# A change to a kernel

A Trainium2 kernel in Tile for eight cores. Each change is traced through the code before it is run; then its result is given, and at the end why.

## The inputs

From the reference program:

~~~python
kernel_name = 'mk_seq_postln_d1_jaxref_r8_15bff9'
_drawn_inputs = setup_float32
def setup_float32(seed: int=0):
    np.random.seed(seed)
    _w = jnp.asarray
    def _L0_attn_setup():
        import jax, jax.numpy as jnp
        import numpy as np
        B, S, E, H = (2, 256, 128, 16)
        D = E // H
        key = jax.random.key(0)
        k1, k2, k3 = jax.random.split(key, 3)
        x = jax.random.normal(k1, (B, S, E), dtype=jnp.float32)
        lim_qkv = np.sqrt(6.0 / (E + 3 * E)).astype(np.float32)
        lim_out = np.sqrt(6.0 / (E + E)).astype(np.float32)
        w_qkv = jax.random.uniform(k2, (E, 3 * E), jnp.float32, -lim_qkv, lim_qkv)
        w_out = jax.random.uniform(k3, (E, E), jnp.float32, -lim_out, lim_out)
        return {'x': x, 'w_qkv': w_qkv, 'w_out': w_out}
    _L0_attn_in = _L0_attn_setup()
    def _L0_ffn_setup():
        import jax, jax.numpy as jnp
        import numpy as np
        B, S = (4, 256)
        D_MODEL, D_FF, N_EXPERTS, TOP_K = (128, 512, 8, 2)
        T = B * S
        CAPACITY_FACTOR, MIN_CAP = (1.25, 4)
        CAP = max(int(CAPACITY_FACTOR * (T * TOP_K / N_EXPERTS)), MIN_CAP)
        key = jax.random.key(0)
        ks = jax.random.split(key, 6)
        def w(k, shape, fan):
            return jax.random.normal(k, shape, jnp.float32) * fan ** (-0.5)
        return {'x': jax.random.normal(ks[0], (B, S, D_MODEL), jnp.float32), 'Wr': w(ks[1], (D_MODEL, N_EXPERTS), D_MODEL), 'W1': w(ks[2], (N_EXPERTS, D_MODEL, D_FF), D_MODEL), 'b1': jnp.zeros((N_EXPERTS, D_FF), jnp.float32), 'W2': w(ks[3], (N_EXPERTS, D_FF, D_MODEL), D_FF), 'b2': jnp.zeros((N_EXPERTS, D_MODEL), jnp.float32), 'fw1': w(ks[4], (D_MODEL, D_FF), D_MODEL), 'fb1': jnp.zeros((D_FF,), jnp.float32), 'fw2': w(ks[5], (D_FF, D_MODEL), D_FF), 'fb2': jnp.zeros((D_MODEL,), jnp.float32)}
    _L0_ffn_in = _L0_ffn_setup()
    _d = {'L0_attn_x': _L0_attn_in['x'], 'L0_attn_w_qkv': _L0_attn_in['w_qkv'], 'L0_attn_w_out': _L0_attn_in['w_out'], 'L0_ffn_Wr': _L0_ffn_in['Wr'], 'L0_ffn_W1': _L0_ffn_in['W1'], 'L0_ffn_b1': _L0_ffn_in['b1'], 'L0_ffn_W2': _L0_ffn_in['W2'], 'L0_ffn_b2': _L0_ffn_in['b2'], 'L0_ffn_fw1': _L0_ffn_in['fw1'], 'L0_ffn_fb1': _L0_ffn_in['fb1'], 'L0_ffn_fw2': _L0_ffn_in['fw2'], 'L0_ffn_fb2': _L0_ffn_in['fb2']}
    _x0 = _d['L0_attn_x']
    _d['L0_attn_x'] = jax.random.normal(jax.random.fold_in(jax.random.key(0), 1), (16, 512, 128), dtype=_x0.dtype)
    del _x0
    return _d
def setup_float32(seed=0):
    import zlib
    import numpy as np
    out = dict(_drawn_inputs(seed))
    spreads = {'L0_ffn_b1': (0.0, 0.46),
     'L0_ffn_b2': (0.0, 0.316),
     'L0_ffn_fb1': (0.0, 0.1),
     'L0_ffn_fb2': (0.0, 0.1)}
    factors = {}
    for name, (base, spread) in spreads.items():
        noise = np.random.default_rng([zlib.crc32(name.encode()), seed]).standard_normal(out[name].shape)
        drawn = base * np.exp(spread * noise) if base else spread * noise
        out[name] = jnp.asarray(drawn.astype(out[name].dtype))
    for name, factor in factors.items():
        out[name] = (out[name] * factor).astype(out[name].dtype)
    return out
def setup_inputs():
    return {k: jnp.asarray(v).astype(jnp.bfloat16) for k, v in setup_float32(0).items()}
~~~

## The kernel

This version passes the check below.

~~~python
import numpy as np
import ml_dtypes
from concourse import bass, mybir
from concourse.libnrt import (
    TRN2_NUM_CORES_PER_NODE,
    PhysicalAddress,
    get_dma_mask_from_physical,
    logical_to_physical_core_id,
)
F32 = mybir.dt.float32
BF = mybir.dt.bfloat16
I32 = mybir.dt.int32
ACTF = mybir.ActivationFunctionType
OP = mybir.AluOpType
AX = mybir.AxisListType
POOL = mybir.EngineType.Pool
H, D, E, S, F = 16, 8, 128, 512, 512
GROUPS = [list(range(8))]
def input_shard_spec():
    return {}
CAP = 320
NS = 324
BIG = 16384.0
CBW, CFW = 768 + NS + 128, 20
PW = 545
KEEP = 96
SAFE = 64.0
BURST = 8
FORCE_OFF = False
SCALE = float(1.0 / np.sqrt(np.float32(8.0)))
def _consts():
    ident = np.eye(128)
    onesw = np.zeros((128, 4, 32))
    for i in range(4):
        onesw[:, i, 8 * i : 8 * i + 8] = 1.0
    kk, mm = np.meshgrid(np.arange(128), np.arange(128), indexing="ij")
    after = (kk > mm).astype(float)
    before = (kk < mm).astype(float)
    iota = np.broadcast_to(np.arange(NS) - 160.0, (128, NS))
    cb = np.concatenate(
        [ident, onesw.reshape(128, 128), after, before, BIG * ident, np.ones((128, 128)), iota, (kk // 8 == mm // 8)], axis=1
    ).astype(ml_dtypes.bfloat16)
    p = np.arange(128)
    cf = np.zeros((128, 20), np.float32)
    for i in range(4):
        cf[:, i] = ((p % 32) // 8 == i)
    cf[:, 4:12] = np.arange(8)
    cf[:, 12:20] = 384.0 * np.arange(8) - BIG - 1.0
    return cb, cf
def slow_path(nc, tc, ins, out, cb_d, cf_d):
    x_d = ins["L0_attn_x"]
    with tc.sbuf_pool(name="s_c", bufs=1) as cp, tc.sbuf_pool(name="s_w", bufs=2) as wk, tc.psum_pool(
        name="s_p", bufs=1
    ) as pm, tc.psum_pool(name="s_q", bufs=2) as pq:
        def const(shape, dtype, name, src):
            t = cp.tile(shape, dtype, name="s_" + name)
            nc.sync.dma_start(out=t[:], in_=src)
            return t
        cb = const([128, CBW], BF, "cb", cb_d[:, :])
        cf = const([128, CFW], F32, "cf", cf_d[:, :])
        wqkv = const([128, 384], BF, "wqkv", ins["L0_attn_w_qkv"][:, :])
        wo = const([128, 128], BF, "wo", ins["L0_attn_w_out"][:, :])
        wr = const([128, 8], BF, "wr", ins["L0_ffn_Wr"][:, :])
        w1 = cp.tile([128, 9, 512], BF, name="s_w1")
        w2 = cp.tile([128, 9, 4, 128], BF, name="s_w2")
        b1 = cp.tile([128, 9, 4], BF, name="s_b1")
        b2 = cp.tile([1, 9, 128], BF, name="s_b2")
        for e in range(9):
            a, b_, c_, d_ = (
                (ins["L0_ffn_W1"][e, :, :], ins["L0_ffn_b1"][e, :], ins["L0_ffn_W2"][e, :, :], ins["L0_ffn_b2"][e, :])
                if e < 8
                else (ins["L0_ffn_fw1"][:, :], ins["L0_ffn_fb1"][:], ins["L0_ffn_fw2"][:, :], ins["L0_ffn_fb2"][:])
            )
            nc.sync.dma_start(out=w1[:, e, :], in_=a)
            nc.sync.dma_start(out=b1[:, e, :], in_=b_.rearrange("(c p) -> p c", p=128))
            nc.sync.dma_start(out=w2[:, e, :, :], in_=c_.rearrange("(c p) d -> p c d", p=128))
            nc.sync.dma_start(out=b2[:, e, :], in_=d_.rearrange("(o d) -> o d", o=1))
        b1f = cp.tile([128, 9, 4], F32, name="s_b1f")
        nc.vector.tensor_copy(b1f[:], b1[:])
        ident, before, ones, bigid = cb[:, 0:128], cb[:, 384:512], cb[:, 640:768], cb[:, 512:640]
        ones_row = cb[0:1, 640:768]
        cs = cp.tile([128, 8], F32, name="s_cs")
        csp = pm.tile([128, 8], F32, tag="s_small", name="s_csp")
        nc.tensor.matmul(csp[:], ones, wr[:], start=True, stop=True)
        nc.vector.tensor_copy(cs[:], csp[:])
        wop = pm.tile([128, 128], BF, tag="s_tr", name="s_wop")
        nc.tensor.transpose(wop[:], wo[:], ident)
        woT = cp.tile([128, 128], BF, name="s_woT")
        nc.vector.tensor_copy(woT[:], wop[:])
        wwp = pm.tile([128, 8], F32, tag="s_small", name="s_wwp")
        nc.tensor.matmul(wwp[:], woT[:], wr[:], start=True, stop=True)
        wowr = cp.tile([128, 8], BF, name="s_wowr")
        nc.vector.tensor_copy(wowr[:], wwp[:])
        carry = cp.tile([128, 8], F32, name="s_carry")
        nc.vector.memset(carry[:], 0.0)
        xT = cp.tile([128, 512], BF, name="s_xT")
        kT = cp.tile([128, 512], BF, name="s_kT")
        V = cp.tile([128, 4, 128], BF, name="s_V")
        def norm(z, o):
            st = wk.tile([128, 6], F32, tag="s_st", name="s_st")
            mv = wk.tile([128, 2], F32, tag="s_mv", name="s_mv")
            rs = wk.tile([128, 1], F32, tag="s_rs", name="s_rs")
            nc.vector.bn_stats(st[:], z)
            nc.vector.bn_aggr(mv[:], st[:])
            nc.vector.tensor_scalar(rs[:], mv[:, 1:2], 1e-5, None, op0=OP.add)
            nc.scalar.activation(rs[:], rs[:], ACTF.Sqrt)
            nc.vector.reciprocal(rs[:], rs[:])
            nc.vector.tensor_scalar(o, z, mv[:, 0:1], rs[:], op0=OP.subtract, op1=OP.mult)
            return mv, rs
        with tc.For_i(0, 16, 1) as b:
            xb = wk.tile([128, 4, 128], BF, tag="s_xb", name="s_xb")
            nc.sync.dma_start(out=xb[:], in_=x_d[bass.ds(b, 1), :, :].rearrange("o (c p) e -> p (o c) e", p=128))
            tp = pq.tile([128, 4, 128], BF, tag="s_t4", name="s_xtp")
            for c in range(4):
                nc.tensor.transpose(tp[:, c, :], xb[:, c, :], ident)
            nc.vector.tensor_copy(xT[:], tp[:].rearrange("p c d -> p (c d)"))
            kp = pq.tile([128, 512], F32, tag="s_big", name="s_kp")
            nc.tensor.matmul(kp[:], wqkv[:, 128:256], xT[:], start=True, stop=True)
            nc.vector.tensor_copy(kT[:], kp[:])
            vp = pq.tile([128, 4, 128], F32, tag="s_big", name="s_vp")
            for c in range(4):
                nc.tensor.matmul(vp[:, c, :], xT[:, c * 128 : (c + 1) * 128], wqkv[:, 256:384], start=True, stop=True)
            nc.vector.tensor_copy(V[:], vp[:])
            with tc.For_i(0, 4, 1) as q:
                rows = bass.ds(q * 128, 128)
                xq = wk.tile([128, 128], BF, tag="s_xq", name="s_xq")
                nc.sync.dma_start(out=xq[:], in_=x_d[bass.ds(b, 1), rows, :].rearrange("o p e -> p (o e)"))
                tr = pm.tile([128, 128], BF, tag="s_tr", name="s_xqp")
                nc.tensor.transpose(tr[:], xq[:], ident)
                xqT = wk.tile([128, 128], BF, tag="s_xqT", name="s_xqT")
                nc.vector.tensor_copy(xqT[:], tr[:])
                qp = pm.tile([128, 128], F32, tag="s_acc", name="s_qp")
                nc.tensor.matmul(qp[:], wqkv[:, 0:128], xqT[:], start=True, stop=True)
                qm = wk.tile([128, 4, 128], BF, tag="s_qm", name="s_qm")
                for i in range(4):
                    nc.vector.tensor_scalar(qm[:, i, :], qp[:], cf[:, i : i + 1], None, op0=OP.mult)
                on = wk.tile([128, 128], BF, tag="s_on", name="s_on")
                for h in range(16):
                    g, i = h // 4, h % 4
                    sc = pq.tile([128, 512], F32, tag="s_big", name="s_sc")
                    nc.tensor.matmul(
                        sc[:], qm[32 * g : 32 * g + 32, i, :], kT[32 * g : 32 * g + 32, :], start=True, stop=True
                    )
                    mx = wk.tile([128, 1], F32, tag="s_mx", name="s_mx")
                    nc.vector.tensor_reduce(mx[:], sc[:], axis=AX.X, op=OP.max)
                    nc.vector.tensor_scalar(mx[:], mx[:], -SCALE, None, op0=OP.mult)
                    p = wk.tile([128, 4, 128], BF, tag="s_pr", name="s_pr")
                    sm = wk.tile([128, 1], F32, tag="s_sm", name="s_sm")
                    nc.scalar.activation(
                        p[:].rearrange("p c t -> p (c t)"), sc[:], ACTF.Exp, bias=mx[:], scale=SCALE, accum_out=sm[:]
                    )
                    nc.vector.reciprocal(sm[:], sm[:])
                    tp2 = pq.tile([128, 4, 128], BF, tag="s_t4", name="s_ptp")
                    for c in range(4):
                        nc.tensor.transpose(tp2[:, c, :], p[:, c, :], ident)
                    pT = wk.tile([128, 4, 128], BF, tag="s_pT", name="s_pT")
                    nc.vector.tensor_copy(pT[:], tp2[:])
                    av = pm.tile([128, 8], F32, tag="s_small", name="s_av")
                    for c in range(4):
                        nc.tensor.matmul(av[:], pT[:, c, :], V[:, c, 8 * h : 8 * h + 8], start=c == 0, stop=c == 3)
                    nc.vector.tensor_scalar(on[:, 8 * h : 8 * h + 8], av[:], sm[:], None, op0=OP.mult)
                tr2 = pm.tile([128, 128], BF, tag="s_tr", name="s_onp")
                nc.tensor.transpose(tr2[:], on[:], ident)
                onT = wk.tile([128, 128], BF, tag="s_onT", name="s_onT")
                nc.vector.tensor_copy(onT[:], tr2[:])
                z = pm.tile([128, 128], F32, tag="s_acc", name="s_z")
                nc.tensor.matmul(z[:], xqT[:], ident, start=True, stop=False)
                nc.tensor.matmul(z[:], onT[:], wo[:], start=False, stop=True)
                x1 = wk.tile([128, 128], BF, tag="s_x1", name="s_x1")
                mv, rs = norm(z[:], x1[:])
                lg = pm.tile([128, 8], F32, tag="s_small", name="s_lg")
                nc.tensor.matmul(lg[:], xqT[:], wr[:], start=True, stop=False)
                nc.tensor.matmul(lg[:], onT[:], wowr[:], start=False, stop=True)
                L = wk.tile([128, 8], F32, tag="s_L", name="s_L")
                t8 = wk.tile([128, 8], F32, tag="s_t8", name="s_t8")
                nc.vector.tensor_scalar(t8[:], cs[:], mv[:, 0:1], None, op0=OP.mult)
                nc.vector.tensor_tensor(L[:], lg[:], t8[:], op=OP.subtract)
                nc.vector.tensor_scalar(L[:], L[:], rs[:], None, op0=OP.mult)
                m8 = wk.tile([128, 8], F32, tag="s_m8", name="s_m8")
                i8 = wk.tile([128, 8], mybir.dt.uint32, tag="s_i8", name="s_i8")
                i8f = wk.tile([128, 8], F32, tag="s_i8f", name="s_i8f")
                nc.vector.max(m8[:], L[:])
                nc.vector.max_index(i8[:], m8[:], L[:])
                nc.vector.tensor_copy(i8f[:], i8[:])
                ex = wk.tile([128, 8], F32, tag="s_ex", name="s_ex")
                nc.vector.tensor_scalar(t8[:], m8[:], m8[:, 0:1], None, op0=OP.subtract)
                Z = wk.tile([128, 2], F32, tag="s_Z", name="s_Z")
                nc.scalar.activation(ex[:], t8[:], ACTF.Exp, accum_out=Z[:, 0:1])
                nc.vector.tensor_tensor(Z[:, 1:2], ex[:, 0:1], ex[:, 1:2], op=OP.add)
                nc.vector.tensor_scalar(Z[:, 0:1], Z[:, 0:1], 1e-9, None, op0=OP.mult)
                nc.vector.tensor_tensor(Z[:, 0:1], Z[:, 0:1], Z[:, 1:2], op=OP.max)
                nc.vector.reciprocal(Z[:, 0:1], Z[:, 0:1])
                nc.vector.tensor_scalar(ex[:], ex[:], Z[:, 0:1], None, op0=OP.mult)
                oh = wk.tile([128, 2, 8], F32, tag="s_oh", name="s_oh")
                W = wk.tile([128, 9], F32, tag="s_W", name="s_W")
                for u in range(2):
                    nc.vector.tensor_scalar(oh[:, u, :], cf[:, 4:12], i8f[:, u : u + 1], None, op0=OP.is_equal)
                A = wk.tile([128, 8], BF, tag="s_A", name="s_A")
                nc.vector.tensor_tensor(A[:], oh[:, 0, :], oh[:, 1, :], op=OP.add)
                nc.vector.tensor_scalar(W[:, 0:8], oh[:, 0, :], ex[:, 0:1], None, op0=OP.mult)
                nc.vector.scalar_tensor_tensor(W[:, 0:8], oh[:, 1, :], ex[:, 1:2], W[:, 0:8], op0=OP.mult, op1=OP.add)
                nfb = wk.tile([128, 1], F32, tag="s_nfb", name="s_nfb")
                nc.vector.memset(nfb[:], 1.0)
                for e in range(8):
                    E_ = wk.tile([128, 1], BF, tag="s_E", name="s_E")
                    nc.vector.tensor_tensor(E_[:], A[:, e : e + 1], nfb[:], op=OP.mult)
                    rk = pm.tile([128, 2], F32, tag="s_small", name="s_rk")
                    nc.tensor.matmul(rk[:, 0:1], bigid, E_[:], start=True, stop=False)
                    nc.tensor.matmul(rk[:, 0:1], before, E_[:], start=False, stop=False)
                    nc.tensor.matmul(rk[:, 0:1], ident, E_[:], start=False, stop=True)
                    nc.tensor.matmul(rk[:, 1:2], ones, E_[:], start=True, stop=True)
                    le = wk.tile([128, 1], F32, tag="s_le", name="s_le")
                    nc.vector.tensor_scalar(
                        le[:], rk[:, 0:1], carry[:, e : e + 1], BIG + CAP, op0=OP.add, op1=OP.is_le
                    )
                    nc.vector.tensor_tensor(nfb[:], nfb[:], le[:], op=OP.mult)
                    nc.vector.tensor_tensor(carry[:, e : e + 1], carry[:, e : e + 1], rk[:, 1:2], op=OP.add)
                nc.vector.tensor_scalar(W[:, 0:8], W[:, 0:8], nfb[:], None, op0=OP.mult)
                nc.vector.tensor_scalar(W[:, 8:9], nfb[:], -1.0, 1.0, op0=OP.mult, op1=OP.add)
                tr3 = pm.tile([128, 128], BF, tag="s_tr", name="s_x1p")
                nc.tensor.transpose(tr3[:], x1[:], ident)
                x1T = wk.tile([128, 128], BF, tag="s_x1T", name="s_x1T")
                nc.vector.tensor_copy(x1T[:], tr3[:])
                acc = wk.tile([128, 128], F32, tag="s_accs", name="s_accs")
                nc.vector.tensor_copy(acc[:], x1[:])
                for e in range(9):
                    hp = pq.tile([128, 4, 128], F32, tag="s_big", name="s_hp")
                    hT = wk.tile([128, 4, 128], BF, tag="s_hT", name="s_hT")
                    for f in range(4):
                        nc.tensor.matmul(hp[:, f, :], w1[:, e, f * 128 : (f + 1) * 128], x1T[:], start=True, stop=True)
                        nc.scalar.activation(hT[:, f, :], hp[:, f, :], ACTF.Gelu, bias=b1f[:, e, f : f + 1])
                    yp = pm.tile([128, 128], F32, tag="s_acc", name="s_yp")
                    nc.tensor.matmul(yp[:], ones_row, b2[:, e, :], start=True, stop=False)
                    for f in range(4):
                        nc.tensor.matmul(yp[:], hT[:, f, :], w2[:, e, f, :], start=False, stop=f == 3)
                    nc.vector.scalar_tensor_tensor(
                        acc[:], yp[:], W[:, e : e + 1], acc[:], op0=OP.mult, op1=OP.add
                    )
                o = wk.tile([128, 128], BF, tag="s_o", name="s_o")
                norm(acc[:], o[:])
                nc.sync.dma_start(out=out[bass.ds(b, 1), rows, :].rearrange("o p e -> p (o e)"), in_=o[:])
def kernel(tc, ins, outs):
    nc = tc.nc
    out = outs[0]
    cb_np, cf_np = _consts()
    cb_d = nc.inline_tensor(cb_np, name="cb")
    cf_d = nc.inline_tensor(cf_np, name="cf")
    table = nc.dram_tensor("ytable", (1024, 384), BF)
    with tc.sbuf_pool(name="flag", bufs=1) as fp:
        flag = fp.tile([1, 1], I32, name="flag")
        with tc.manual_schedule(engines={mybir.EngineType.Activation, mybir.EngineType.PE}):
            fast_path(nc, tc, ins, out, cb_d, cf_d, table, flag)
        if not FORCE_OFF:
            go = nc.values_load(flag[:], min_val=0, max_val=1)
            with tc.If(go > 0):
                slow_path(nc, tc, ins, out, cb_d, cf_d)
def bc(ap, axis, n):
    dims = [tuple(d) for d in ap.ap]
    dims.insert(axis, (0, n))
    return bass.AP(ap.tensor, ap.offset, dims)
def to_rank0(arm):
    first = arm.logical - arm.logical % 8
    phys = [logical_to_physical_core_id(first + r, arm.node_id_4, trn_type="TRN2") for r in range(8)]
    return PhysicalAddress.from_phys(phys[0]).pnc, [get_dma_mask_from_physical(s, phys[0]) for s in phys]
def fast_path(nc, tc, ins, out, cb_d, cf_d, table, flag):
    with tc.sbuf_pool(name="const", bufs=1) as cp, tc.sbuf_pool(name="sm", bufs=3) as sm, tc.sbuf_pool(
        name="work", bufs=2
    ) as wk, tc.sbuf_pool(name="pp", bufs=5) as pp, tc.psum_pool(name="sc", bufs=2) as scp, tc.psum_pool(
        name="av", bufs=2
    ) as avp, tc.psum_pool(name="ms", bufs=2) as msp:
        evT = cp.tile([36, 8, 128], BF, name="evT")
        every = cp.tile([128, 8, 512], BF, name="every")
        gath = [cp.tile([128, 8, 512], BF, name=f"gath{b}") for b in range(2)]
        with tc.collective(
            replica_groups=GROUPS, shared_outs=[evT[:], every[:], table[:, :], gath[0][:], gath[1][:]], sems=7
        ) as cc:
            run(nc, tc, ins, out, cb_d, cf_d, table, flag, cp, sm, wk, pp, scp, avp, msp, cc, evT, every, gath)
def run(nc, tc, ins, out, cb_d, cf_d, table, flag, cp, sm, wk, pp, scp, avp, msp, cc, evT, every, gath):
    pid = nc.sync.partition_id()
    x_sb = [cp.tile([128, 4, 128], BF, name=f"x{b}") for b in range(2)]
    nc.sync.dma_start(
        out=x_sb[0][:], in_=ins["L0_attn_x"][bass.ds(pid, 1), :, :].rearrange("o (p c) e -> p (o c) e", c=4)
    )
    cb = cp.tile([128, CBW], BF, name="cbt")
    nc.scalar.dma_start(out=cb[:, 0:256], in_=cb_d[:, 0:256])
    wqkv = cp.tile([128, 384], BF, name="wqkv")
    nc.scalar.dma_start(out=wqkv[:], in_=ins["L0_attn_w_qkv"][:, :])
    cf = cp.tile([128, CFW], F32, name="cft")
    nc.scalar.dma_start(out=cf[:], in_=cf_d[:, :])
    def load(shape, name, src):
        t = cp.tile(shape, BF, name=name)
        nc.sync.dma_start(out=t[:], in_=src)
        return t
    nc.sync.dma_start(
        out=x_sb[1][:], in_=ins["L0_attn_x"][bass.ds(pid + 8, 1), :, :].rearrange("o (p c) e -> p (o c) e", c=4)
    )
    nc.sync.dma_start(out=cb[:, 256:CBW], in_=cb_d[:, 256:CBW])
    wo = cp.tile([128, 128], BF, name="wo")
    for c in range(4):
        rows = ins["L0_attn_w_out"][:, :].rearrange(
            "(g1 g0 i1 i0 d) m -> g0 i0 g1 i1 d m", g1=2, g0=2, i1=2, i0=2
        )[c // 2, c % 2]
        for g1 in range(2):
            nc.sync.dma_start(out=wo[32 * c + 16 * g1 : 32 * c + 16 * g1 + 16, :], in_=rows[g1])
    wr = load([128, 8], "wr", ins["L0_ffn_Wr"][:, :])
    fw1 = load([128, 512], "fw1", ins["L0_ffn_fw1"][:, :])
    fw2 = load([128, 4, 128], "fw2", ins["L0_ffn_fw2"][:, :].rearrange("(c p) d -> p c d", p=128))
    fb1 = load([128, 4], "fb1", ins["L0_ffn_fb1"][:].rearrange("(c p) -> p c", p=128))
    fb2 = load([1, 128], "fb2", ins["L0_ffn_fb2"][:].rearrange("(o d) -> o d", o=1))
    own = bass.ds(pid, 1)
    W1 = load([128, 512], "W1", ins["L0_ffn_W1"][own, :, :].rearrange("o p f -> p (o f)"))
    W2 = load([128, 4, 128], "W2", ins["L0_ffn_W2"][own, :, :].rearrange("o (c p) d -> p (o c) d", p=128))
    b1 = load([128, 4], "b1", ins["L0_ffn_b1"][own, :].rearrange("o (c p) -> p (o c)", p=128))
    b2 = load([1, 128], "b2", ins["L0_ffn_b2"][own, :])
    pidv = nc.vector.partition_id()
    ident = cb[:, 0:128]
    onesw = cb[:, 128:256].rearrange("p (i c) -> p i c", i=4)
    after, before, bigid = cb[:, 256:384], cb[:, 384:512], cb[:, 512:640]
    ones = cb[:, 640:768]
    ones_row = cb[0:1, 640:768]
    iota = cb[:, 768 : 768 + NS]
    hsum = cb[:, 768 + NS : 896 + NS]
    eidx, ebase = cf[:, 4:12], cf[:, 12:20]
    wsrc = cp.tile([128, 512], BF, name="wsrc")
    nc.vector.memset(wsrc[:], 0.0)
    zw = cp.tile([128, 32], BF, name="zw")
    nc.vector.memset(zw[:], 0.0)
    zw = zw[:]
    vw = []
    for b in range(2):
        t = cp.tile([128, 4, 512], BF, name=f"vw{b}")
        nc.gpsimd.memset(t[:], 0.0)
        vw.append(t)
    heads = {}
    def head(b):
        ps = msp.tile([128, 512], BF, tag="ms", name=f"xtp{b}")
        for c in range(4):
            nc.tensor.transpose(ps[:, c * 128 : (c + 1) * 128], x_sb[b][:, c, :], ident)
        xT = cp.tile([128, 512], BF, name=f"xT{b}")
        nc.vector.tensor_copy(xT[:], ps[:])
        yield 1
        psk = msp.tile([128, 512], F32, tag="ms", name=f"kp{b}")
        nc.tensor.matmul(psk[:], wqkv[:, 128:256], xT[:], start=True, stop=True)
        psq = msp.tile([128, 512], F32, tag="ms", name=f"qp{b}")
        nc.tensor.matmul(psq[:], wqkv[:, 0:128], xT[:], start=True, stop=True)
        kT = cp.tile([128, 512], BF, name=f"kT{b}")
        if b == 0:
            nc.scalar.copy(kT[:], psk[:])
        else:
            nc.vector.tensor_copy(kT[:], psk[:])
        yield 2
        qT = cp.tile([128, 512], BF, name=f"qT{b}")
        nc.vector.tensor_copy(qT[:], psq[:])
        qm = cp.tile([128, 4, 512], BF, name=f"qm{b}")
        for i in range(4):
            nc.vector.tensor_scalar(qm[:, i, :], qT[:], cf[:, i : i + 1], None, op0=OP.mult)
        psv = msp.tile([128, 4, 2, 64], F32, tag="ms", name=f"vp{b}")
        wv = wqkv[:, 256:384].rearrange("k (g1 g0 i1 x) -> k g1 i1 g0 x", g1=2, g0=2, i1=2)
        for c in range(4):
            for g1 in range(2):
                nc.tensor.matmul(
                    psv[:, c, g1, :], xT[:, c * 128 : (c + 1) * 128], wv[:, g1], start=True, stop=True
                )
        for c in range(4):
            v = vw[b][:, c, :]
            va = bass.AP(v.tensor, v.offset, [v.ap[0], (136, 4), (32, 4), (1, 8)])
            nc.vector.tensor_copy(va, psv[:, c, :, :].rearrange("p g (m k d) -> p (g m) k d", m=2, d=8))
        ab = sm.tile([128, 2], F32, tag="ab", name="ab")
        nc.vector.tensor_reduce(ab[:, 0:1], qT[:], axis=AX.X, op=OP.max, apply_absolute_value=True)
        nc.vector.tensor_reduce(ab[:, 1:2], kT[:], axis=AX.X, op=OP.max, apply_absolute_value=True)
        nc.vector.tensor_tensor(bnd[:, b : b + 1], ab[:, 0:1], ab[:, 1:2], op=OP.mult)
        heads[b] = (xT, kT, qm)
    bnd = cp.tile([128, 2], F32, name="bnd")
    state = {"pend": [], "n": 0}
    class Unit:
        def __init__(self, b, c0, c1):
            self.b, self.c0, self.c1 = b, c0, c1
            self.n = (c1 - c0) * 128
            k = 256 // self.n
            self.steps = [
                (n, tuple(range(m, m + k)), t) for n in range(2) for m in range(0, 2, k) for t in range(4)
            ]
            self.ab = None
    def scores(u, step):
        xT, kT, qm = heads[u.b]
        n, ms, t = step
        dst = scp.tile([128, 2, 512], F32, tag="sc", name="sc")
        for g0 in range(2):
            r = slice(32 * (2 * n + g0), 32 * (2 * n + g0) + 32)
            nc.tensor.matmul(
                dst[:, g0, :], kT[r, t * 128 : (t + 1) * 128],
                qm[r, 2 * ms[0] : 2 * ms[-1] + 2, u.c0 * 128 : u.c1 * 128],
                start=True, stop=True,
            )
        p = pp.tile([128, 2, 512], BF, tag="p", name="p")
        nc.scalar.activation(p[:], dst[:], ACTF.Exp, scale=SCALE)
        return p
    def values(u, step, p):
        n, ms, t = step
        if u.ab is None:
            u.ab = avp.tile([128, 512], F32, tag="ab", name="ab")
        A, B = u.ab[:, 0 : u.n], u.ab[:, 256 : 256 + u.n]
        if not (n == 0 and 0 in ms and t == 0):
            nc.tensor.matmul(A[0:32, 0:KEEP], zw, p[:, 0, 0:KEEP], start=False, stop=False)
        for w in range(2):
            for m in ms:
                q = 2 * n + m
                first, last = (q == 0 and t == 0), (q == 3 and t == 3)
                for c in range(4):
                    j = 2 * (m - ms[0]) + c % 2
                    src = p[:, c // 2, j * u.n : (j + 1) * u.n]
                    if w == 0:
                        nc.tensor.matmul(
                            A[32 * c : 32 * c + 32, :], vw[u.b][:, t, q * 128 + c * 32 : q * 128 + c * 32 + 32], src,
                            start=first, stop=False,
                        )
                    else:
                        nc.tensor.matmul(
                            B[32 * c : 32 * c + 32, :], onesw[:, q, :], src, start=False, stop=last
                        )
    tasks = []
    def spawn(gen, delay=0):
        tasks.append([state["n"] + delay, gen])
    def run_due(every_one=False):
        for task in list(tasks):
            while task in tasks and (every_one or task[0] <= state["n"]):
                d = next(task[1], None)
                if d is None:
                    tasks.remove(task)
                else:
                    task[0] = state["n"] + d
                    if every_one:
                        break
    def attend(u, hooks=()):
        for k, step in enumerate(u.steps):
            for at, fn in hooks:
                if at == k:
                    fn()
            p = scores(u, step)
            state["n"] += 1
            if state["n"] < 6:
                nc.tensor.matmul(warm[:], wsrc[:, 0:128], wsrc[:], start=True, stop=True)
            flush(1)
            state["pend"].append((u, step, p))
            run_due()
    def flush(left=0):
        while len(state["pend"]) > left:
            values(*state["pend"].pop(0))
    def rsqrt(o, var):
        shp = list(var.shape)
        v = sm.tile(shp, F32, tag="rv", name="rv")
        y = sm.tile(shp, F32, tag="ry", name="ry")
        t = sm.tile(shp, F32, tag="rt", name="rt")
        nc.vector.tensor_scalar(v[:], var, 1e-5, None, op0=OP.add)
        nc.vector.tensor_scalar(y[:].bitcast(I32), v[:].bitcast(I32), 1, None, op0=OP.arith_shift_right)
        nc.vector.tensor_scalar(
            y[:].bitcast(I32), y[:].bitcast(I32), -1.0, float(0x5F3759DF), op0=OP.mult, op1=OP.add
        )
        for it in range(2):
            nc.vector.tensor_tensor(t[:], y[:], y[:], op=OP.mult)
            nc.vector.scalar_tensor_tensor(t[:], t[:], -0.5, v[:], op0=OP.mult, op1=OP.mult)
            nc.vector.scalar_tensor_tensor(o if it == 1 else y[:], t[:], 1.5, y[:], op0=OP.add, op1=OP.mult)
    def stats(z, mv):
        st = sm.tile([128, 4, 6], F32, tag="st", name="st")
        for c in range(z.shape[1]):
            nc.vector.bn_stats(st[:, c, :], z[:, c, :])
        for c in range(z.shape[1]):
            nc.vector.bn_aggr(mv[:, c, :], st[:, c, :])
    def scale(z, o, mv, rs):
        for c in range(z.shape[1]):
            nc.vector.tensor_scalar(
                o[:, c, :], z[:, c, :], mv[:, c, 0:1], rs[:, c : c + 1], op0=OP.subtract, op1=OP.mult
            )
    mv1 = [cp.tile([128, 4, 2], F32, name=f"mv{b}") for b in range(2)]
    rs1 = [cp.tile([128, 4], F32, name=f"rs{b}") for b in range(2)]
    x1 = [cp.tile([128, 4, 128], BF, name=f"x1_{b}") for b in range(2)]
    x1T = [cp.tile([128, 512], BF, name=f"x1T{b}") for b in range(2)]
    lgs = cp.tile([128, 4, 8], F32, name="lgs")
    marks36 = cp.tile([128, 36], BF, name="marks36")
    oh = [cp.tile([128, 4, 8], F32, name=f"oh{u}") for u in range(2)]
    w12 = cp.tile([128, 4, 2], F32, name="w12")
    m8 = cp.tile([128, 4, 8], F32, name="m8")
    mk = cp.tile([128, 8, 36], BF, name="mk")
    done = set()
    def post1(u):
        b, n, c0, c1 = u.b, u.n, u.c0, u.c1
        cols = slice(c0 * 128, c1 * 128)
        xT = heads[b][0]
        R = wk.tile([128, 256], F32, tag="R", name="R")
        nc.vector.reciprocal(R[:, 0:n], u.ab[:, 256 : 256 + n])
        On = wk.tile([128, 256], BF, tag="On", name="On")
        nc.vector.tensor_tensor(On[:, 0:n], u.ab[:, 0:n], R[:, 0:n], op=OP.mult)
        yield 3
        z = msp.tile([128, 4, 128], F32, tag="ms", name="z")
        for c in range(c0, c1):
            o = On[:, (c - c0) * 128 : (c - c0 + 1) * 128]
            nc.tensor.matmul(z[:, c - c0, :], xT[:, c * 128 : (c + 1) * 128], ident, start=True, stop=False)
            nc.tensor.matmul(z[:, c - c0, :], o, wo[:], start=False, stop=True)
            if b == 0:
                l = z[:, 2, (c - c0) * 8 : (c - c0) * 8 + 8]
                nc.tensor.matmul(l, xT[:, c * 128 : (c + 1) * 128], wr[:], start=True, stop=False)
                nc.tensor.matmul(l, o, wowr[:], start=False, stop=True)
        zz = z[:, 0 : c1 - c0, :]
        mv, rs = mv1[b][:, c0:c1, :], rs1[b][:, c0:c1]
        stats(zz, mv)
        if b == 0:
            k = c1 - c0
            L = sm.tile([128, 4, 8], F32, tag="L", name="L")
            L = L[:, 0:k, :]
            nc.vector.tensor_tensor(L, bc(mv[:, :, 0], 2, 8), bc(cs[:], 1, k), op=OP.mult)
            nc.vector.tensor_tensor(
                lgs[:, c0:c1, :], z[:, 2, 0 : 8 * k].rearrange("p (c e) -> p c e", e=8), L, op=OP.subtract
            )
            i8 = sm.tile([128, 4, 8], mybir.dt.uint32, tag="i8", name="i8")
            i8f = sm.tile([128, 4, 8], F32, tag="i8f", name="i8f")
            for c in range(k):
                nc.vector.max(m8[:, c0 + c, :], lgs[:, c0 + c, :])
            for c in range(k):
                nc.vector.max_index(i8[:, c, :], m8[:, c0 + c, :], lgs[:, c0 + c, :])
            nc.vector.tensor_copy(i8f[:, 0:k, :], i8[:, 0:k, :])
            for j in range(2):
                nc.vector.tensor_tensor(
                    oh[j][:, c0:c1, :], bc(eidx, 1, k), bc(i8f[:, 0:k, j], 2, 8), op=OP.is_equal
                )
            nc.vector.tensor_tensor(
                marks36[:, 8 * c0 : 8 * c1].rearrange("p (c e) -> p c e", e=8),
                oh[0][:, c0:c1, :], oh[1][:, c0:c1, :], op=OP.add,
            )
            if c1 == 4:
                spawn(share_marks(), 5)
        rsqrt(rs, mv[:, :, 1])
        scale(zz, x1[b][:, c0:c1, :], mv, rs)
        if b == 0 and c1 == 4:
            cc.remote_dma_broadcast_einops(
                every[:], x1[0][:].rearrange("p c d -> p (c d)"), remote_sem=cc.sems[4], repeat="R p f -> S p R f"
            )
        yield 5 if b else 8
        ps = msp.tile([128, 512], BF, tag="ms", name="x1tp")
        for c in range(c0, c1):
            nc.tensor.transpose(ps[:, (c - c0) * 128 : (c - c0 + 1) * 128], x1[b][:, c, :], ident)
        nc.vector.tensor_copy(x1T[b][:, cols], ps[:, 0:n])
        if b == 0 and c1 == 4:
            spawn(weights(), 0)
    def share_marks():
        tp = msp.tile([36, 128], BF, tag="ms", name="mkT")
        nc.tensor.transpose(tp[:], marks36[:], ident)
        mkT = cp.tile([36, 128], BF, name="mkTs")
        nc.vector.tensor_copy(mkT[:], tp[:])
        cc.remote_dma_broadcast_einops(evT[:], mkT[:], remote_sem=cc.sems[5], repeat="R p f -> S p R f")
        cc.wait_inc(cc.sems[5], 16, acquire=[evT[:]])
        yield 6
        ps = msp.tile([128, 8, 36], BF, tag="ms", name="mkps")
        for r in range(8):
            nc.tensor.transpose(ps[:, r, :], evT[:, r, :], ident[0:36, 0:36])
        nc.vector.tensor_copy(mk[:], ps[:])
        yield 1
        spawn(route())
    def weights():
        dl = cp.tile([128, 4, 8], F32, name="dl")
        nc.vector.tensor_tensor(dl[:], m8[:], bc(m8[:, :, 0], 2, 8), op=OP.subtract)
        nc.vector.tensor_tensor(dl[:], dl[:], bc(rs1[0][:], 2, 8), op=OP.mult)
        yield 2
        ex = cp.tile([128, 4, 8], F32, name="ex")
        nc.scalar.activation(ex[:], dl[:], ACTF.Exp)
        Z = cp.tile([128, 4], F32, name="Z")
        nc.vector.tensor_reduce(Z[:], ex[:], axis=AX.X, op=OP.add)
        s2 = cp.tile([128, 4], F32, name="s2")
        nc.vector.tensor_tensor(s2[:], ex[:, :, 0], ex[:, :, 1], op=OP.add)
        nc.vector.scalar_tensor_tensor(s2[:], Z[:], 1e-9, s2[:], op0=OP.mult, op1=OP.max)
        nc.vector.reciprocal(s2[:], s2[:])
        nc.vector.tensor_tensor(w12[:], ex[:, :, 0:2], bc(s2[:], 2, 2), op=OP.mult)
    NJ = 32
    RK = cp.tile([128, 8, NJ], F32, name="RK")
    nfb = cp.tile([128, NJ], F32, name="nfb")
    Tp = cp.tile([128, 8, NJ + 1], BF, name="Tp")
    zero = cp.tile([128, NJ], F32, name="zero")
    AN = cp.tile([128, 2, NJ], BF, name="AN")
    def route():
        def marks(e):
            return mk[:, :, 0:32].rearrange("p r (c e) -> p r c e", e=8)[:, :, :, e]
        thr = BIG + CAP
        for e in range(8):
            E_ = AN[:, e % 2, :]
            if e == 0:
                nc.vector.tensor_copy(E_.rearrange("p (r c) -> p r c", c=4), marks(0))
            T = Tp[:, e, :]
            nc.vector.tensor_tensor_scan(T[:, 1 : NJ + 1], E_, zero[:], 0.0, op0=OP.add, op1=OP.add)
            if e == 0:
                yield 1
            rk = msp.tile([128, NJ], F32, tag="ms", name="rk")
            nc.tensor.matmul(rk[:], bigid, E_, start=True, stop=False)
            nc.tensor.matmul(rk[:], after, bc(T[:, 0:NJ:4], 2, 4), start=False, stop=False)
            nc.tensor.matmul(rk[:], before, bc(T[:, 4 : NJ + 1 : 4], 2, 4), start=False, stop=False)
            nc.tensor.matmul(rk[:], ident, T[:, 1 : NJ + 1], start=False, stop=True)
            if e < 7:
                nxt = AN[:, (e + 1) % 2, :]
                tmp = sm.tile([128, NJ], BF, tag="ant", name="ant")
                nc.vector.tensor_tensor(
                    tmp[:].rearrange("p (r c) -> p r c", c=4), marks(e + 1),
                    nfb[:].rearrange("p (r c) -> p r c", c=4), op=OP.mult,
                )
                nc.vector.scalar_tensor_tensor(nxt, rk[:], thr, tmp[:], op0=OP.is_le, op1=OP.mult)
            nc.vector.scalar_tensor_tensor(nfb[:], rk[:], thr, nfb[:], op0=OP.is_le, op1=OP.mult)
            nc.vector.tensor_copy(RK[:, e, :], rk[:])
            yield 1
        sv = cp.tile([128, NJ], F32, name="sv")
        nc.vector.tensor_scalar(
            sv[:], RK[:, bass.ds(pidv, 1), :].rearrange("p o j -> p (o j)"), -(BIG + 161.0), None, op0=OP.add
        )
        cc.wait_inc(cc.sems[4], 16, acquire=[every[:]])
        spawn(expert_in(sv), 1)
        gather_index()
    xeT = cp.tile([128, NS], BF, name="xeT")
    def expert_in(sv):
        xe = msp.tile([128, NS], F32, tag="ms", name="xe")
        for j in range(NJ):
            r, c = j // 4, j % 4
            o = wk.tile([128, NS], BF, tag="onehot", name="onehot", bufs=6)
            nc.vector.tensor_scalar(o[:], iota, sv[:, j : j + 1], None, op0=OP.is_equal)
            nc.tensor.matmul(xe[:], every[:, r, c * 128 : (c + 1) * 128], o[:], start=j == 0, stop=j == NJ - 1)
            if j % 4 == 3 and j < NJ - 1:
                yield 1
        nc.vector.tensor_copy(xeT[:], xe[:])
        check_flag()
        done.add("expert_in")
    def check_flag():
        tot = msp.tile([128, 8], F32, tag="ms", name="tot")
        nc.tensor.matmul(tot[:], ones, Tp[:, :, NJ], start=True, stop=True)
        room = sm.tile([128, 8], F32, tag="room", name="room")
        cnt = sm.tile([128, 2], F32, tag="cnt", name="cnt")
        nc.vector.tensor_scalar(room[:], tot[:], float(CAP), 0.0, op0=OP.is_lt, op1=OP.add, accum_out=cnt[:, 0:1])
        nc.vector.tensor_reduce(cnt[:, 1:2], mk[:, :, 32], axis=AX.X, op=OP.add)
        nc.vector.tensor_scalar(cnt[:, 0:1], cnt[:, 0:1], 1.5, None, op0=OP.is_gt)
        nc.vector.tensor_tensor(cnt[:, 0:1], cnt[:, 0:1], cnt[:, 1:2], op=OP.add)
        nc.vector.tensor_scalar(flag[:], cnt[0:1, 0:1], 0.5, None, op0=OP.is_gt)
    Y = cp.tile([128, 3, 128], BF, name="Y")
    hTe = cp.tile([128, 4, NS], BF, name="hTe")
    hTs = [cp.tile([128, 4, 512], BF, name=f"hT{b}") for b in range(2)]
    def expert_ffn1():
        for f in range(4):
            hp = msp.tile([128, NS], F32, tag="ms", name="hpe")
            nc.tensor.matmul(hp[:], W1[:, f * 128 : (f + 1) * 128], xeT[:], start=True, stop=True)
            nc.scalar.activation(hTe[:, f, :], hp[:], ACTF.Gelu, bias=b1f[:, f : f + 1])
    def expert_ffn2():
        yp = msp.tile([128, 3, 128], F32, tag="ms", name="yp")
        n = NS // 3
        for u in range(3):
            nc.tensor.matmul(yp[0:n, u, :], ones_row[:, 0:n], b2[:], start=True, stop=False)
            for f in range(4):
                nc.tensor.matmul(yp[0:n, u, :], hTe[:, f, u::3], W2[:, f, :], start=False, stop=f == 3)
        nc.vector.tensor_copy(Y[0:n], yp[0:n])
        cc.remote_dma_broadcast_einops(
            table[:, :], Y[:].rearrange("p u d -> p (u d)"), remote_sem=cc.sems[6], repeat="R p f -> S (R p) f"
        )
        cc.wait_inc(cc.sems[6], 16, acquire=[table[:, :]])
    wn = cp.tile([128, 4, 2], F32, name="wn")
    fbo = cp.tile([128, 4], F32, name="fbo")
    gi = [cp.tile([128, 4], mybir.dt.uint32, name=f"gi{u}") for u in range(2)]
    yg = [cp.tile([128, 4, 128], BF, name=f"yg{u}") for u in range(2)]
    def gather_index():
        nfbo = cp.tile([128, 4], F32, name="nfbo")
        nc.vector.tensor_copy(
            nfbo[:], nfb[:].rearrange("p (r c) -> p r c", c=4)[:, bass.ds(pidv, 1), :].rearrange("p o c -> p (o c)")
        )
        rko = cp.tile([128, 8, 4], F32, name="rko")
        nc.vector.tensor_copy(
            rko[:],
            RK[:].rearrange("p e (r c) -> p e r c", c=4)[:, :, bass.ds(pidv, 1), :].rearrange("p e o c -> p e (o c)"),
        )
        nc.vector.tensor_tensor(rko[:], rko[:], bc(ebase, 2, 4), op=OP.add)
        for u in range(2):
            g = cp.tile([128, 4, 8], F32, name=f"g{u}")
            nc.vector.tensor_tensor(g[:], oh[u][:], rko[:].rearrange("p e c -> p c e"), op=OP.mult)
            gs = cp.tile([128, 4], F32, name=f"gs{u}")
            nc.vector.tensor_reduce(gs[:], g[:], axis=AX.X, op=OP.add)
            nc.vector.tensor_tensor(gi[u][:], gs[:], nfbo[:], op=OP.mult)
        nc.vector.tensor_tensor(wn[:], w12[:], bc(nfbo[:], 2, 2), op=OP.mult)
        nc.vector.tensor_scalar(fbo[:], nfbo[:], -1.0, 1.0, op0=OP.mult, op1=OP.add)
    def gather_rows():
        for c in range(4):
            for u in range(2):
                nc.gpsimd.indirect_dma_start(
                    out=yg[u][:, c, :], out_offset=None,
                    in_=table[:, :].rearrange("r (u d) -> (r u) d", d=128),
                    in_offset=bass.IndirectOffsetOnAxis(ap=gi[u][:, c : c + 1], axis=0),
                )
    def ffn1(b, c0, c1):
        n = (c1 - c0) * 128
        for f in range(4):
            hp = msp.tile([128, 512], F32, tag="ms", name="hp")
            nc.tensor.matmul(
                hp[:, 0:n], fw1[:, f * 128 : (f + 1) * 128], x1T[b][:, c0 * 128 : c1 * 128], start=True, stop=True
            )
            nc.scalar.activation(
                hTs[b][:, f, c0 * 128 : c1 * 128], hp[:, 0:n], ACTF.Gelu, bias=fb1f[:, f : f + 1]
            )
    def ffn2(b, c0, c1, with_x1):
        z2 = msp.tile([128, 4, 128], F32, tag="ms", name="z2")
        for c in range(c0, c1):
            d = z2[:, c - c0, :]
            cs_ = slice(c * 128, (c + 1) * 128)
            if with_x1:
                nc.tensor.matmul(d, x1T[b][:, cs_], ident, start=True, stop=False)
            nc.tensor.matmul(d, ones_row, fb2[:], start=not with_x1, stop=False)
            for f in range(4):
                nc.tensor.matmul(d, hTs[b][:, f, cs_], fw2[:, f, :], start=False, stop=f == 3)
        return z2[:, 0 : c1 - c0, :]
    os_ = [cp.tile([128, 4, 128], BF, name=f"o{b}") for b in range(2)]
    def norm2(z, b, c0, c1):
        mv = sm.tile([128, 4, 2], F32, tag="mv2", name="mv2")
        rs = sm.tile([128, 4], F32, tag="rs2", name="rs2")
        mv, rs = mv[:, 0 : c1 - c0, :], rs[:, 0 : c1 - c0]
        stats(z, mv)
        rsqrt(rs, mv[:, :, 1])
        scale(z, os_[b][:, c0:c1, :], mv, rs)
    def send(k, b, c0, c1):
        for arm in tc.SwitchCoreId([POOL]):
            r = arm.logical % 8
            pnc, masks = to_rank0(arm)
            cc.remote_dma(
                gath[b][:, r, c0 * 128 : c1 * 128], os_[b][:, c0:c1, :].rearrange("p c d -> p (c d)"),
                remote_sem=cc.sems[k], pid=pnc, routing_id=arm.pa.rid, dma_engine_mask=masks[r],
            )
            if r == 0:
                cc.wait_inc(
                    cc.sems[k], sum(m.bit_count() for m in masks), acquire=[gath[b][:, :, c0 * 128 : c1 * 128]]
                )
    def store(b, c0, c1):
        for arm in tc.SwitchCoreId([mybir.EngineType.SP]):
            if arm.logical % 8 == 0:
                nc.sync.dma_start(
                    out=out[8 * b : 8 * b + 8, :, :].rearrange("r (p c) e -> p r c e", c=4)[:, :, c0:c1, :],
                    in_=gath[b][:, :, c0 * 128 : c1 * 128].rearrange("p r (c e) -> p r c e", e=128),
                )
    nc.vector.memset(nfb[:], 1.0)
    nc.vector.memset(zero[:], 0.0)
    nc.vector.memset(Tp[:], 0.0)
    nc.vector.memset(Y[:], 0.0)
    nc.vector.memset(marks36[:], 0.0)
    cs = cp.tile([128, 8], F32, name="cs")
    wowr = cp.tile([128, 8], BF, name="wowr")
    fb1f = cp.tile([128, 4], F32, name="fb1f")
    b1f = cp.tile([128, 4], F32, name="b1f")
    def router_consts():
        wop = msp.tile([128, 128], BF, tag="ms", name="wop")
        nc.tensor.transpose(wop[:], wo[:], ident)
        woT = cp.tile([128, 128], BF, name="woT")
        nc.vector.tensor_copy(woT[:], wop[:])
        yield 1
        rp = msp.tile([128, 16], F32, tag="ms", name="rp")
        nc.tensor.matmul(rp[:, 0:8], ones, wr[:], start=True, stop=True)
        nc.tensor.matmul(rp[:, 8:16], woT[:], wr[:], start=True, stop=True)
        nc.vector.tensor_copy(cs[:], rp[:, 0:8])
        nc.vector.tensor_copy(wowr[:], rp[:, 8:16])
        nc.vector.tensor_copy(fb1f[:], fb1[:])
        nc.vector.tensor_copy(b1f[:], b1[:])
    def flag_own():
        hb = cp.tile([128, 2], BF, name="hb")
        nc.vector.tensor_scalar(hb[:], bnd[:], SCALE, None, op0=OP.mult)
        yield 1
        bp = msp.tile([128, 2], F32, tag="ms", name="bp")
        nc.tensor.matmul(bp[:], hsum, hb[:], start=True, stop=True)
        big = cp.tile([128, 2], BF, name="big")
        nc.vector.tensor_scalar(big[:], bp[:], SAFE, None, op0=OP.is_gt)
        yield 1
        bp2 = msp.tile([128, 2], F32, tag="ms", name="bp2")
        nc.tensor.matmul(bp2[:], ones, big[:], start=True, stop=True)
        nc.vector.tensor_reduce(marks36[:, 32:33], bp2[:], axis=AX.X, op=OP.max)
    warm = avp.tile([128, 512], F32, tag="ab", name="warm")
    for _ in range(13):
        nc.tensor.matmul(warm[:], wsrc[:, 0:128], wsrc[:], start=True, stop=True)
    U = [Unit(0, 0, 2), Unit(0, 2, 4), Unit(1, 0, 2), Unit(1, 2, 4)]
    for _ in head(0):
        nc.tensor.matmul(warm[:], wsrc[:, 0:128], wsrc[:], start=True, stop=True)
    attend(U[0], [(2, lambda: spawn(router_consts())), (5, lambda: spawn(head(1)))])
    attend(U[1], [(2, lambda: spawn(post1(U[0]))), (8, lambda: spawn(flag_own()))])
    attend(U[2], [(2, lambda: spawn(post1(U[1])))])
    def burst():
        while "expert_in" not in done:
            run_due(True)
        expert_ffn1()
        ffn1(0, 0, 4)
        expert_ffn2()
        gather_rows()
    attend(U[3], [(2, lambda: spawn(post1(U[2]))), (BURST, burst)])
    flush()
    spawn(post1(U[3]))
    run_due(True)
    zp = ffn2(0, 0, 4, False)
    z2 = cp.tile([128, 4, 128], F32, name="z2s")
    for c in range(4):
        nc.vector.scalar_tensor_tensor(
            z2[:, c, :], zp[:, c, :], fbo[:, c : c + 1], x1[0][:, c, :], op0=OP.mult, op1=OP.add
        )
    ffn1(1, 0, 2)
    run_due(True)
    zz = ffn2(1, 0, 2, True)
    norm2(zz, 1, 0, 2)
    send(1, 1, 0, 2)
    store(1, 0, 2)
    while tasks:
        run_due(True)
    ffn1(1, 2, 4)
    for c in range(4):
        for u in range(2):
            nc.vector.scalar_tensor_tensor(
                z2[:, c, :], yg[u][:, c, :], wn[:, c, u : u + 1], z2[:, c, :], op0=OP.mult, op1=OP.add
            )
    norm2(z2[:], 0, 0, 4)
    send(0, 0, 0, 4)
    store(0, 0, 4)
    zz = ffn2(1, 2, 4, True)
    norm2(zz, 1, 2, 4)
    send(2, 1, 2, 4)
    store(1, 2, 4)
~~~

## The check

Each version is built for the chip and then run in the instruction-level simulator with its race detector on. The run must end, and the outputs must be finite and agree with the reference within bounds. A version can fail by a data race, a semaphore race, a deadlock, NaN or inf, wrong values, a read of memory that it has not written, or a refusal by the build. The simulator fills memory that was never written with NaN and refuses most reads of bytes that still belong to an earlier tile. Tile gives a tile its slot at its first write; tiles of one tag take their slots in the order in which the code first writes them, while other ready work may be reordered; a deadlock over slots is found when the kernel is built.

## Change 1, to the kernel above

~~~diff
--- before.py
+++ after.py
@@ -25,7 +25,7 @@
 PW = 545
 KEEP = 96
 SAFE = 64.0
-BURST = 8
+BURST = 13
 FORCE_OFF = False
 SCALE = float(1.0 / np.sqrt(np.float32(8.0)))
 def _consts():
@@ -487,10 +487,11 @@
         cols = slice(c0 * 128, c1 * 128)
         xT = heads[b][0]
         R = wk.tile([128, 256], F32, tag="R", name="R")
-        nc.vector.reciprocal(R[:, 0:n], u.ab[:, 256 : 256 + n])
         On = wk.tile([128, 256], BF, tag="On", name="On")
-        nc.vector.tensor_tensor(On[:, 0:n], u.ab[:, 0:n], R[:, 0:n], op=OP.mult)
-        yield 3
+        for o in range(0, n, 128):
+            nc.vector.reciprocal(R[:, o : o + 128], u.ab[:, 256 + o : 384 + o])
+            nc.vector.tensor_tensor(On[:, o : o + 128], u.ab[:, o : o + 128], R[:, o : o + 128], op=OP.mult)
+        yield 2
         z = msp.tile([128, 4, 128], F32, tag="ms", name="z")
         for c in range(c0, c1):
             o = On[:, (c - c0) * 128 : (c - c0 + 1) * 128]
@@ -527,13 +528,9 @@
                 oh[0][:, c0:c1, :], oh[1][:, c0:c1, :], op=OP.add,
             )
             if c1 == 4:
-                spawn(share_marks(), 5)
+                spawn(share_marks(), 3)
         rsqrt(rs, mv[:, :, 1])
         scale(zz, x1[b][:, c0:c1, :], mv, rs)
-        if b == 0 and c1 == 4:
-            cc.remote_dma_broadcast_einops(
-                every[:], x1[0][:].rearrange("p c d -> p (c d)"), remote_sem=cc.sems[4], repeat="R p f -> S p R f"
-            )
         yield 5 if b else 8
         ps = msp.tile([128, 512], BF, tag="ms", name="x1tp")
         for c in range(c0, c1):
@@ -547,8 +544,11 @@
         mkT = cp.tile([36, 128], BF, name="mkTs")
         nc.vector.tensor_copy(mkT[:], tp[:])
         cc.remote_dma_broadcast_einops(evT[:], mkT[:], remote_sem=cc.sems[5], repeat="R p f -> S p R f")
+        cc.remote_dma_broadcast_einops(
+            every[:], x1[0][:].rearrange("p c d -> p (c d)"), remote_sem=cc.sems[4], repeat="R p f -> S p R f"
+        )
         cc.wait_inc(cc.sems[5], 16, acquire=[evT[:]])
-        yield 6
+        yield 3
         ps = msp.tile([128, 8, 36], BF, tag="ms", name="mkps")
         for r in range(8):
             nc.tensor.transpose(ps[:, r, :], evT[:, r, :], ident[0:36, 0:36])
@@ -579,12 +579,20 @@
         def marks(e):
             return mk[:, :, 0:32].rearrange("p r (c e) -> p r c e", e=8)[:, :, :, e]
         thr = BIG + CAP
+        nc.vector.tensor_copy(AN[:, 0, :].rearrange("p (r c) -> p r c", c=4), marks(0))
         for e in range(8):
             E_ = AN[:, e % 2, :]
-            if e == 0:
-                nc.vector.tensor_copy(E_.rearrange("p (r c) -> p r c", c=4), marks(0))
             T = Tp[:, e, :]
             nc.vector.tensor_tensor_scan(T[:, 1 : NJ + 1], E_, zero[:], 0.0, op0=OP.add, op1=OP.add)
+            if e > 0:
+                nc.vector.scalar_tensor_tensor(nfb[:], rk[:], thr, nfb[:], op0=OP.is_le, op1=OP.mult)
+                nc.vector.tensor_copy(RK[:, e - 1, :], rk[:])
+            if e < 7:
+                tmp = sm.tile([128, NJ], BF, tag="ant", name="ant")
+                nc.vector.tensor_tensor(
+                    tmp[:].rearrange("p (r c) -> p r c", c=4), marks(e + 1),
+                    nfb[:].rearrange("p (r c) -> p r c", c=4), op=OP.mult,
+                )
             if e == 0:
                 yield 1
             rk = msp.tile([128, NJ], F32, tag="ms", name="rk")
@@ -593,23 +601,16 @@
             nc.tensor.matmul(rk[:], before, bc(T[:, 4 : NJ + 1 : 4], 2, 4), start=False, stop=False)
             nc.tensor.matmul(rk[:], ident, T[:, 1 : NJ + 1], start=False, stop=True)
             if e < 7:
-                nxt = AN[:, (e + 1) % 2, :]
-                tmp = sm.tile([128, NJ], BF, tag="ant", name="ant")
-                nc.vector.tensor_tensor(
-                    tmp[:].rearrange("p (r c) -> p r c", c=4), marks(e + 1),
-                    nfb[:].rearrange("p (r c) -> p r c", c=4), op=OP.mult,
-                )
-                nc.vector.scalar_tensor_tensor(nxt, rk[:], thr, tmp[:], op0=OP.is_le, op1=OP.mult)
-            nc.vector.scalar_tensor_tensor(nfb[:], rk[:], thr, nfb[:], op0=OP.is_le, op1=OP.mult)
-            nc.vector.tensor_copy(RK[:, e, :], rk[:])
-            yield 1
+                nc.vector.scalar_tensor_tensor(AN[:, (e + 1) % 2, :], rk[:], thr, tmp[:], op0=OP.is_le, op1=OP.mult)
+                yield 1
+        nc.vector.tensor_copy(RK[:, 7, :], rk[:])
         sv = cp.tile([128, NJ], F32, name="sv")
         nc.vector.tensor_scalar(
             sv[:], RK[:, bass.ds(pidv, 1), :].rearrange("p o j -> p (o j)"), -(BIG + 161.0), None, op0=OP.add
         )
         cc.wait_inc(cc.sems[4], 16, acquire=[every[:]])
         spawn(expert_in(sv), 1)
-        gather_index()
+        nc.vector.scalar_tensor_tensor(nfb[:], rk[:], thr, nfb[:], op0=OP.is_le, op1=OP.mult)
     xeT = cp.tile([128, NS], BF, name="xeT")
     def expert_in(sv):
         xe = msp.tile([128, NS], F32, tag="ms", name="xe")
@@ -618,9 +619,10 @@
             o = wk.tile([128, NS], BF, tag="onehot", name="onehot", bufs=6)
             nc.vector.tensor_scalar(o[:], iota, sv[:, j : j + 1], None, op0=OP.is_equal)
             nc.tensor.matmul(xe[:], every[:, r, c * 128 : (c + 1) * 128], o[:], start=j == 0, stop=j == NJ - 1)
-            if j % 4 == 3 and j < NJ - 1:
+            if j % 5 == 4 and j < NJ - 1:
                 yield 1
         nc.vector.tensor_copy(xeT[:], xe[:])
+        gather_index()
         check_flag()
         done.add("expert_in")
     def check_flag():
@@ -782,7 +784,8 @@
         ffn1(0, 0, 4)
         expert_ffn2()
         gather_rows()
-    attend(U[3], [(2, lambda: spawn(post1(U[2]))), (BURST, burst)])
+        spawn(post1(U[2]))
+    attend(U[3], [(BURST, burst)])
     flush()
     spawn(post1(U[3]))
     run_due(True)
@@ -792,6 +795,7 @@
         nc.vector.scalar_tensor_tensor(
             z2[:, c, :], zp[:, c, :], fbo[:, c : c + 1], x1[0][:, c, :], op0=OP.mult, op1=OP.add
         )
+    run_due(True)
     ffn1(1, 0, 2)
     run_due(True)
     zz = ffn2(1, 0, 2, True)
~~~

### Trace

1. The hunks, in order.
 - `BURST` goes from 8 to 13: the step of `attend(U[3])` that runs `burst`.
 - `post1`: the reciprocal and multiply are split into 128-column pieces of `R`, `On` and `u.ab`; `yield 3` becomes `yield 2`.
 - `post1`: the delay of `share_marks` goes from 5 to 3, and the broadcast of `x1[0]` into `every` (sems[4]) leaves.
 - `share_marks`: that broadcast appears after the `evT` broadcast (sems[5]) and before its wait; `yield 6` becomes `yield 3`.
 - `route`: the reads of `rk` by `nfb` and `RK` move one trip later, `tmp` is built before the matmuls, the last trip has no yield, and `gather_index()` leaves.
 - `expert_in`: a yield every five `j`; `gather_index()` comes after the `xeT` copy.
 - `burst` spawns `post1(U[2])` at its end; the hook at step 2 is gone.
 - The tail gains one `run_due(True)` after the `z2` loop.

2. Clock. Each unit has n = 256, k = 1, so 2*2*4 = 16 steps. `state["n"]` is 1..16 in U0, 17..32 in U1, 33..48 in U2 and 49..64 in U3. `flush(1)` before the append keeps up to two steps pending, so a unit's last `values` is issued at k = 1 of the next unit. `post1(U[0])` and `post1(U[1])` are spawned at k = 2, after that.

3. Split normalisation. For o = 0 the denominator is `u.ab[:, 256:384]` and the numerator 0:128; for o = 128 they are 384:512 and 128:256. Together they cover the same 256 columns of `R` and `On`. One PSUM tensor input feeds each vector instruction, the other being `R` in SBUF; the Trainium skill allows at most one tensor input from PSUM. The loop integer `o` is later rebound to a slice of `On`, after its last use. No byte is left out.

4. Is `x1[0]` complete when it is broadcast? `post1(U[0])` runs at 19 and 21, writing chunks 0 and 1. `post1(U[1])` is spawned at 34, runs `On` at 35, and at 37 does z, `marks36` and `spawn(share_marks(), 3)`, due at 40. `spawn` runs no body, and `scale(zz, x1[b]...)` follows in the same trip at 37. `share_marks` then runs at 40, so all four chunks are written earlier in the code. Nothing writes `x1[0]` again, so the outgoing read has no later writer.

5. `marks36` at 40. Column 32 comes from `flag_own`, spawned at 24, running at 25, 26 and 27; columns 33..35 are from the memset. `bnd` comes from both heads, `head(1)` having been spawned at n = 5. All precede the transpose.

6. Semaphores. Each rank sends `evT` on sems[5], then `every` on sems[4], then `cc.wait_inc(cc.sems[5], 16, acquire=[evT[:]])`. The two arrivals count on different semaphores, so `every` cannot satisfy the `evT` wait. The wait on sems[4] stands in `route`, after its broadcast in the code and before `expert_in` reads `every`. Can ranks wait on each other for ever? Every rank issues both sends before the first `cc.wait_inc` in the code, and the data that the `evT` send carries come only from local marks. No cycle.

7. Route. `share_marks` runs at 43 (`mk`) and 44 (`spawn(route())`). At 45: marks(0) into AN[0], scan 0, `tmp` from marks(1) and `nfb` = 1, yield. At 46: rk0 matmuls, then AN[1] from rk0 and `tmp`. At 47 (e = 1): scan of AN[1], `nfb` by rk0, `RK[:, 0]`, `tmp` = marks(2)*`nfb`, matmuls rk1, AN[0]. Trip e runs at 46 + e, so e = 7 at 53.
 Is `tmp` built from the right `nfb`? Formerly at trip e it used `nfb` after ranks 0..e-1; now `if e > 0` applies rank e-1 just before, so it is the same product. `RK` rows 0..6 come from trips 1..7 and row 7 from the copy after the loop, before `sv`. The last `nfb` factor (rk7) is applied after `spawn(expert_in(sv), 1)`, still within the same resumption.

8. AN overwrite. At e = 1 AN[0] is written after scan 0 and rk0's `bigid` matmul read it. The write also consumes rk1, which the PE computes later than rk0 in program order, and dependencies on the tile are tracked. No value is lost.

9. Does `rk` held over a yield starve tag "ms" (two slots)? From 46 to 53 one `rk` is live across yields. At each trip `nfb` and `RK` read rk(e-1) before rk(e)'s first matmul in the code, so at most two are live and rk(e-1) has no later reader. Other users in that window: `post1(U[1])` takes its `x1tp` at 45, ahead of rk0; `weights` at 46 and 48 takes none; `post1(U[2])` no longer exists until the burst. The suspicion of a third live tile closes on the removed hook at step 2. `tmp` lives from 45 to 46 in a tag of three, without trouble.

10. `expert_in` is due at 54. Yields fall at j = 4, 9, 14, 19, 24, 29: six, so its trips are at 54..59 and the end (j = 30, 31) at 60, which is k = 11 of U3. `xe` holds one slot; `tot` in `check_flag` takes the other. The `start`/`stop` conditions on j are untouched. By k = 13 `expert_in` is in `done`, so the loop in `burst` makes no trip.

11. `gather_index` at 60 reads `nfb` (53), `RK` (53), `oh` (37) and `w12` (48): all written. `gi` is written before `gather_rows` in `burst` at k = 13; `fbo` and `wn` are read only in the tail.

12. Late `post1(U[2])`. It is spawned with n = 61 and runs at 62 (`On`), then at 64 (z, x1). U2's accumulator lies in one "ab" slot until 62; U3's takes the other, U1's having been read at 35. No third "ab" tile is written, so there is no blocking.

13. Tail. The first `run_due(True)` finishes `post1(U[2])` (x1T[1] columns 0:256) and runs `On` for U3. `zp` is used and read out. The added `run_due(True)` runs U3's z and scale. `ffn1(1, 0, 2)` reads columns 0:256, already written. The next `run_due(True)` writes columns 256:512, which `ffn1(1, 2, 4)` reads afterwards. `mv1[1]`, `rs1[1]` and `x1[1]` are indexed by chunk and do not mix.

14. Burst contents. `ffn1(0, 0, 4)` needs x1T[0] columns 256:512, written at 45. `expert_ffn1` needs `xeT`, written at 60. Each `hp` is consumed by its own Gelu, so "ms" has room there. Pool sizes do not grow.

15. Weighing. No fault was found. The riskiest new access is `rk` read one resumption later, which could meet another `ms` tile or a rebound name; `nfb[:], rk[:]` and the `RK[:, e - 1, :]` copy stand before `rk = msp.tile(...)`, and no third "ms" tile falls in 46..53. The second risk, the `every` broadcast beside the `evT` wait, closes on separate semaphores and a finished `x1[0]`. The forecast is a pass, with some doubt left for the unseen collective implementation.

Verdict before the run: it passes the check (chance of passing: 88 in 100).

### Result

The version passed the check.

## Why change 1 passed

A near version read memory that it had not written, or went out of bounds:

~~~text
concourse.bass_interp.WorkerFailure: Worker process crashed during simulation: 1 (exit code 1), 2 (exit code 1), 3 (exit code 1), 4 (exit code 1), 5 (exit code 1), 6 (exit code 1), 7 (exit code 1), 8 (exit code 1)
Worker 1 raised RuntimeError: Attempt to read data for sbuf tensor x1T1_186 (id: 38) accessed memory that's uninitialized
(The other workers' errors are in this exception's `raised`, and on stderr.)
~~~

From that version to this one:

~~~diff
--- before.py
+++ after.py
@@ -785,7 +785,6 @@
         expert_ffn2()
         gather_rows()
+        spawn(post1(U[2]))
     attend(U[3], [(BURST, burst)])
-    spawn(post1(U[2]))
-    run_due(True)
     flush()
     spawn(post1(U[3]))
@@ -797,4 +796,5 @@
             z2[:, c, :], zp[:, c, :], fbo[:, c : c + 1], x1[0][:, c, :], op0=OP.mult, op1=OP.add
         )
+    run_due(True)
     ffn1(1, 0, 2)
     run_due(True)
~~~

The place that could most easily break is `ffn1(1, 0, 2)`, which reads columns 0:256 of `x1T[1]`. Only the third resumption of `post1(U[2])` writes them, through `nc.vector.tensor_copy(x1T[b][:, cols], ps[:, 0:n])`. Change 1 takes away the early spawn at step 2 and puts `spawn(post1(U[2]))` at the end of `burst`.

Counted out, the spawn happens at n = 61. The first resumption is at 62 (`On`), the second at 64 (z and `x1`), and the third in the tail's first `run_due(True)`, which stands before `ffn1(1, 0, 2)`.

The near version spawns after `attend` returns. Its first `run_due(True)` makes `On` and its second makes z and `x1`. No third one precedes `ffn1(1, 0, 2)`, so that matmul reads an unwritten tile, and the message names `x1T1_186` as "uninitialized". The message names the tile but not the reading instruction; this matmul is the likely one.

By the code, either the spawn inside `burst` or the added `run_due(True)` would supply the third resumption (each alone: not run). The version has both, and the added call then moves `post1(U[3])` ahead.

The rule, from the message and the stated check, is that the columns of a tile which a matmul such as this one reads must be written before it reads them. The number of resumptions comes from the code.

On a chip. No chip run of this version is shown, and a pass in the simulator leaves that open.

The trace in hindsight. The forecast was right. Step 13 decided it: its first `run_due(True)` "finishes `post1(U[2])`", resting on the times 62 and 64 in step 12, which recount correctly. Step 15 ranked `rk` as the riskiest access, but the near run shows that the thin margin was the x1T[1] columns, which step 13 had closed. Step 15's doubt about the unseen collective implementation is settled: `cc.wait_inc` by default only declares a count and holds no engine, so later accesses to `every` and `evT` do the waiting, and the two declarations are on different semaphores. The pass also settles the "ms" slots of step 9 for the build.

To carry over. When a change spawns a multi-stage generator later, count its yields against the remaining `run_due` calls, and check that the stage which writes a tile is resumed before the first reader in the code.
